# A change to a kernel

A Trainium2 kernel in Tile for eight cores. Each change is traced through the code before it is run; then its result is given, and at the end why.

## The inputs

From the reference program:

~~~python
kernel_name = 'mk_adj_resnorm_d2_adj_128_ddecc1'
def setup_float32(seed: int = 0):
    np.random.seed(seed)
    _w = jnp.asarray
    def _rec_inputs():
        import jax
        import jax.numpy as jnp
        _gk = jax.random.key(0)
        x = -0.0005207 + 1.001 * jax.random.normal(jax.random.fold_in(_gk, 1), (3327, 128), jnp.float32)
        _a = jax.random.bernoulli(jax.random.fold_in(_gk, 2), 0.00120228, (3327, 3327))
        _a = jnp.logical_or(_a, jnp.eye(3327, dtype=bool))
        _af = _a.astype(jnp.float32)
        _af = _af * jax.random.uniform(jax.random.fold_in(_gk, 3), (3327, 3327), jnp.float32, 0.05, 1)
        adj = _af
        return x, adj
    x, adj = _rec_inputs()
    def _L0_gnn_setup():
        import jax, jax.numpy as jnp
        import numpy as np
        N = 16384
        IN_DIM = 128
        OUT_DIM = 128
        def _message(X, A, W):
            deg = jnp.sum(A, axis=1, keepdims=True)
            A_norm = A / jnp.where(deg > 0, deg, 1.0)
            return A_norm @ X @ W
        key = jax.random.key(0)
        k1, k2, k3, k4 = jax.random.split(key, 4)
        X = jax.random.normal(k1, (N, IN_DIM), dtype=jnp.float32)
        A = jax.random.uniform(k2, (N, N), dtype=jnp.float32)
        W_in = jax.random.normal(k3, (IN_DIM, OUT_DIM), dtype=jnp.float32) / np.sqrt(IN_DIM)
        W_out = jax.random.normal(k4, (IN_DIM, OUT_DIM), dtype=jnp.float32) / np.sqrt(IN_DIM)
        return {'X': X, 'A': A, 'W_in': W_in, 'W_out': W_out}
    _L0_gnn_all = _L0_gnn_setup()
    _L0_gnn_in = {k: v for k, v in _L0_gnn_all.items() if k in ('W_in', 'W_out', )}
    del _L0_gnn_all
    def _L1_gnn_setup():
        import jax, jax.numpy as jnp
        import numpy as np
        N = 1024
        D = 128
        H = 8
        key = jax.random.key(0)
        ks = jax.random.split(key, 7)
        s = (D * H) ** (-0.5)
        return {'x': jax.random.normal(ks[0], (N, D), dtype=jnp.float32), 'spatial_encoding': jax.random.normal(ks[1], (N, N), dtype=jnp.float32), 'edge_encoding': jax.random.normal(ks[2], (N, N), dtype=jnp.float32), 'Wq': jax.random.normal(ks[3], (D * H, D), dtype=jnp.float32) * s, 'Wk': jax.random.normal(ks[4], (D * H, D), dtype=jnp.float32) * s, 'Wv': jax.random.normal(ks[5], (D * H, D), dtype=jnp.float32) * s, 'Wo': jax.random.normal(ks[6], (D, D * H), dtype=jnp.float32) * s}
    _L1_gnn_all = _L1_gnn_setup()
    _L1_gnn_in = {k: v for k, v in _L1_gnn_all.items() if k in ('Wq', 'Wk', 'Wv', 'Wo', )}
    del _L1_gnn_all
    return {
        "x": x,
        "adj": adj,
        "L0_gnn_W_in": _L0_gnn_in["W_in"],
        "L0_gnn_W_out": _L0_gnn_in["W_out"],
        "L1_gnn_Wq": _L1_gnn_in["Wq"],
        "L1_gnn_Wk": _L1_gnn_in["Wk"],
        "L1_gnn_Wv": _L1_gnn_in["Wv"],
        "L1_gnn_Wo": _L1_gnn_in["Wo"],
    }
def setup_inputs():
    return {k: jnp.asarray(v).astype(jnp.bfloat16) for k, v in setup_float32(0).items()}
~~~

## The kernel

This version passes the check below. Parts that the changes do not touch are left out, as marked.

~~~python
import math
from contextlib import ExitStack
import concourse.bass as bass
from concourse import mybir
from concourse.masks import make_identity
BF = mybir.dt.bfloat16
F32 = mybir.dt.float32
ACT = mybir.ActivationFunctionType
ALU = mybir.AluOpType
N = 3327
D = 128
NT = 26
RW = 416
EPS = 1e-5
SCALE = float(D) ** -0.5
GROUPS = [list(range(8))]
CHUNKS = [(0, 4), (4, 4), (8, 4), (12, 4), (16, 4), (20, 4), (24, 2)]
HR = [(0, 105), (105, 104), (209, 104), (313, 104)]
FR = [(0, 104), (104, 104), (208, 104), (312, 105)]
HEAD_ELEMS = N * 8
BASE = 1024
FLAT = 428032
SAFE = (30.0 / (1.02 * D * SCALE)) ** 2
BMAX = math.exp(40.0)
def input_shard_spec():
    return {}
def kernel(tc, ins, outs):
# ... lines 28 to 39 left out
    with ExitStack() as st:
        cst = st.enter_context(tc.tile_pool(name="cst", bufs=1))
        dram = st.enter_context(tc.tile_pool(name="dram", bufs=1, space=bass.MemoryType.DRAM))
        qd = dram.tile([FLAT], BF, name="qd")
        kd = dram.tile([FLAT], BF, name="kd")
        vd = dram.tile([FLAT], BF, name="vd")
        od = dram.tile([2 * FLAT], BF, name="od")
        bg = [dram.tile([8, 128, NT * 16 * n], BF, name=f"bg{k}") for k, (_, n) in enumerate(CHUNKS)]
        bnd_in = dram.tile([1024], F32, name="bnd_in")
        bnd_out = dram.tile([8 * 1024], F32, name="bnd_out")
        identb = cst.tile([128, 128], BF, name="identb")
        identf = cst.tile([128, 128], F32, name="identf")
        x1f = cst.tile([105, 4, D], F32, name="x1f")
        woT = cst.tile([128, 8, D], BF, name="woT")
        wTb = cst.tile([128, NT * 128], BF, name="wTb")
        wT = wTb[:, 0:3072].rearrange("p (a b) -> p a b", a=3)
        xT = cst.tile([128, 417], BF, name="xT")
        mhalf = cst.tile([128, 4], F32, name="mhalf")
        mineb = cst.tile([128, NT * 416], BF, name="mineb")
        mine = [mineb[:, NT * 16 * c0:NT * 16 * (c0 + n)].rearrange("p (t c) -> p t c", t=NT) for c0, n in CHUNKS]
        wsq = cst.tile([128, 2], F32, name="wsq")
        bext = cst.tile([128, 2, 8], F32, name="bext")
        nc.vector.memset(bext[:], 1.0)
        rng = cst.tile([128, 1456], BF, name="rng")
        x1b = cst.tile([105, 4, D], BF, name="x1b")
        mv = cst.tile([105, 4, 2], F32, name="mv")
        ve = cst.tile([105, 4], F32, name="ve")
        rstd = cst.tile([105, 4], F32, name="rstd")
        z = rng[0:105, 0:1024].bitcast(F32).rearrange("p (f c) -> p f c", f=4)
        unsafe = cst.tile([1, 1], mybir.dt.int32, name="unsafe")
        vaug = [cst.tile([128, NT, 4, 32], BF, name=f"vaug{i}") for i in range(2)]
        kpad = cst.tile([128, NT, 4, 32], BF, name="kpad")
        qpad = cst.tile([128, NT, 4, 32], BF, name="qpad")
        kt = [cst.tile([128, NT * 128], BF, name=f"kt{i}") for i in range(2)]
        qt = [cst.tile([128, NT * 128], BF, name=f"qt{i}") for i in range(2)]
        head = ExitStack()
        hp = head.enter_context(tc.tile_pool(name="hp", bufs=1))
        hps = head.enter_context(tc.tile_pool(name="hps", bufs=1, space=bass.MemoryType.PSUM))
        ar = [hp.tile([105, NT * 128], BF, name=f"ar{a}") for a in range(4)]
        aw = hp.tile([128, NT, 418], BF, name="aw")
        xs = hp.tile([128, NT, D + 1], BF, name="xs")
        w0 = hp.tile([128, 2, D], BF, name="w0")
        wnat = hp.tile([128, 3, 8, D], BF, name="wnat")
        warm = hp.tile([128, 512], BF, name="warm")
        at = hp.tile([128, NT, 417], BF, name="at")
        xr = hp.tile([105, 4, D], BF, name="xr")
        onec = hp.tile([128, 1], BF, name="onec")
        ones4 = hp.tile([128, 4], BF, name="ones4")
# ... lines 88 to 129 left out
        py0 = hps.tile([108, 3, D + 1], F32, name="py")
        wps = hps.tile([128, 512], F32, name="mm")
        pw0 = hps.tile([128, 512], F32, name="pw0")
        pw = [None] + [hps.tile([128, 512], F32, name=f"pw{i}") for i in range(1, 4)]
        for i in range(20):
            nc.tensor.matmul(wps[:], lhsT=warm[:, 0:128], rhs=warm[:], start=True, stop=True)
        yi = hp.tile([128, 417], BF, name="yi")
        yo_w = hp.tile([128, 418], BF, name="yo_w")
        yo = hp.tile([128, 417], BF, name="yo")
# ... lines 139 to 141 left out
        def wt_transpose(i, eng=None):
            pt = hps.tile([128, 1024], BF, name="tr", bufs=2) if i < 2 else hps.tile([128, 1024], BF, name="pw3")
            for b in range(8):
                nc.tensor.transpose(pt[:, b * 128:(b + 1) * 128], wnat[:, i, b, :], identb[:])
            dst, src = wT[:, i, :].rearrange("c (j h) -> c h j", h=8), pt[:].rearrange("c (h j) -> c h j", h=8)
            if eng is None:
                nc.scalar.copy(out=dst, in_=src)
            else:
                eng.tensor_copy(out=dst, in_=src)
        nc.gpsimd.memset(kpad[:], 0.0)
        def inv_deg(ps, n, R):
            m = hp.tile([109, 3, 2], F32, name="dm", bufs=5)
            nc.vector.tensor_scalar(out=m[0:R, 0:n, 0:1], in0=ps[0:R, 0:n, D:D + 1], scalar1=0.0, scalar2=None, op0=ALU.is_le)
            nc.vector.scalar_tensor_tensor(out=m[0:R, 0:n, 1:2], in0=ps[0:R, 0:n, D:D + 1], scalar=0.0, in1=m[0:R, 0:n, 0:1], op0=ALU.max, op1=ALU.add)
            nc.vector.reciprocal(m[0:R, 0:n, 1:2], m[0:R, 0:n, 1:2])
            return m
        def scaled(ps, i, m, R):
            yn = hp.tile([109, D], BF, name="yn", bufs=8)
            nc.vector.tensor_scalar(out=yn[0:R, :], in0=ps[0:R, i, 0:D], scalar1=m[0:R, i, 1:2], scalar2=None, op0=ALU.mult)
            return yn
        def at_block(a, dve=(), gs=(0, 1, 2), banks=("tr", "tr", "tr")):
            l0, R = HR[a]
            for gi in gs:
                t0, tn = ((0, 9), (9, 9), (18, 8))[gi]
                pt = hps.tile([128, 9, 106], BF, name=banks[gi], bufs=2 if banks[gi] == "tr" else 1)
                for t in range(tn):
                    nc.tensor.transpose(pt[:, t, 0:R], ar[a][0:R, bass.ds(t0 + t, 128, step=NT)], identb[0:R, 0:R])
                if gi in dve:
                    nc.vector.tensor_copy(out=at[:, t0:t0 + tn, l0:l0 + R], in_=pt[:, 0:tn, 0:R])
                else:
                    nc.scalar.copy(out=at[:, t0:t0 + tn, l0:l0 + R], in_=pt[:, 0:tn, 0:R])
        def in_block(a, ts=range(NT)):
            l0, R = HR[a]
            dst = py0[0:R, 0, :] if a == 0 else pyb[0:R, a - 1, :]
            for t in ts:
                nc.tensor.matmul(dst, lhsT=at[:, t, l0:l0 + R], rhs=xs[:, t, :], start=(t == 0), stop=(t == NT - 1))
        def in_flip(a, yn):
            l0, R = HR[a]
            pt = hps.tile([128, 9, 106], BF, name=("tr", "mm", "pw0", "pw2")[a], bufs=1 if a else 2)
            nc.tensor.transpose(pt[:, 0, 0:R], yn[0:R, :], identb[0:R, 0:R])
            nc.vector.tensor_copy(out=yi[:, l0:l0 + R], in_=pt[:, 0, 0:R])
        FW = [(0, 109), (109, 103), (212, 103), (315, 103)]
        def out_block(i, ts):
            l0, R = FW[i]
            for t in ts:
                nc.tensor.matmul((pw0 if i == 0 else pw[i])[0:R, 0:D + 1], lhsT=aw[:, t, l0:l0 + R], rhs=xs[:, t, :], start=(t == 0), stop=(t == NT - 1))
        def out_flip(i, yn):
            l0, R = FW[i]
            pt = hps.tile([128, 9, 110], BF, name="tr", bufs=2)
            nc.tensor.transpose(pt[:, 0, 0:R], yn[0:R, :], identb[0:R, 0:R])
            nc.vector.tensor_copy(out=yo_w[:, l0:l0 + R], in_=pt[:, 0, 0:R])
        def ln_stats(fs):
            ln_sums(fs, ln_mm(fs))
        def ln_mm(fs):
            pzs = []
            pz3 = hps.tile([128, 3, D], F32, name="pw1") if len(fs) > 1 else None
            for f in fs:
                l0, R = HR[f]
                pz = hps.tile([128, 512], F32, name="mm") if f == 0 else pz3[:, f - 1, :]
                nc.tensor.matmul(pz[0:R, 0:D], lhsT=yi[:, l0:l0 + R], rhs=w0[:, 0, :], start=True, stop=False)
                nc.tensor.matmul(pz[0:R, 0:D], lhsT=yo[:, l0:l0 + R], rhs=w0[:, 1, :], start=False, stop=True)
                pzs.append(pz)
            return pzs
        def ln_sums(fs, pzs):
            bss = []
            for f, pz in zip(fs, pzs):
                R = HR[f][1]
                nc.vector.tensor_tensor(out=z[0:R, f, :], in0=pz[0:R, 0:D], in1=xr[0:R, f, :], op=ALU.add)
            for f in fs:
                R = HR[f][1]
                bs = hp.tile([105, 6], F32, name="bs", bufs=4)
                nc.vector.bn_stats(out=bs[0:R, :], in_=z[0:R, f, :])
                bss.append(bs)
            for f, bs in zip(fs, bss):
                R = HR[f][1]
                nc.vector.bn_aggr(out=mv[0:R, f, :], in_=bs[0:R, :])
        def ln_rstd(f0, f1):
            nc.vector.tensor_scalar(out=ve[:, f0:f1], in0=mv[:, f0:f1, 1], scalar1=EPS, scalar2=None, op0=ALU.add)
            nc.gpsimd.tensor_tensor(out=rstd[:, f0:f1], in0=ve[:, f0:f1], in1=mhalf[0:105, f0:f1], op=ALU.pow)
        def ln_x1(f):
            l0, R = HR[f]
            nc.vector.tensor_scalar(out=x1b[0:R, f, :], in0=z[0:R, f, :], scalar1=mv[0:R, f, 0:1], scalar2=rstd[0:R, f:f + 1],
                                    op0=ALU.subtract, op1=ALU.mult)
        def ln_xt(f):
            l0, R = HR[f]
            pt = hps.tile([128, 1024], BF, name="pw0")
            nc.tensor.transpose(pt[:, 0:R], x1b[0:R, f, :], identb[0:R, 0:R])
            nc.vector.tensor_copy(out=xT[:, l0:l0 + R], in_=pt[:, 0:R])
        def make_mine(k):
            c0, n = CHUNKS[k]
            nc.scalar.activation(out=mine[k].rearrange("p a (t b) -> p a t b", b=16),
                                 in_=at[:, :, 1:417].rearrange("p a (b t) -> p a t b", t=NT)[:, :, c0:c0 + n, :], func=ACT.Exp, scale=2.0)
        def qkv_dma(f, i, sb):
            l0, R = HR[f]
            dst = (qd, kd, vd)[i]
            nc.sync.dma_start(out=dst[bass.ds(pid * 128 + l0 * 1024, R * 1024)].rearrange("(p f) -> p f", f=1024), in_=sb[0:R, :])
        def dview(t, hg, parts, p0, elems, o=0):
            return bass.AP(t[:].tensor, t[:].offset + BASE + HEAD_ELEMS * 4 * hg + 208 * p0 + o, [[208, parts], [HEAD_ELEMS, 4], [1, elems]])
        def qkv_first(i, eng=None):
            l0, R = HR[0]
            sb = hp.tile([105, 1024], BF, name="qkvsb", bufs=3)
            for h in range(2):
                pz = hps.tile([128, 512], F32, name=("mm", "pw0")[h])
                nc.tensor.matmul(pz[0:R, :], lhsT=xT[:, l0:l0 + R], rhs=wT[:, i, h * 512:(h + 1) * 512], start=True, stop=True)
                if eng is None:
                    nc.vector.tensor_copy(out=sb[0:R, h * 512:(h + 1) * 512], in_=pz[0:R, :])
                else:
                    nc.scalar.copy(out=sb[0:R, h * 512:(h + 1) * 512], in_=pz[0:R, :])
            qkv_dma(0, i, sb)
        mk3 = cst.tile([1, 2], BF, name="mk3")
        kvc = [cst.tile([128, 4, 208], BF, name=f"kvc{i}") for i in range(3)]
        def fill_v(hg, eng=nc.gpsimd):
            src = kvc[2][:].rearrange("p r (t h) -> p r t h", h=8)
            for p1, t0, t1 in ((128, 0, NT - 1), (127, NT - 1, NT)):
                eng.tensor_copy(out=vaug[hg % 2][0:p1, t0:t1, :, 0:8].rearrange("p t r h -> p r t h"), in_=src[0:p1, :, t0:t1, :])
        def pad_kq(t0, t1, eng=nc.vector):
            for dst, src in ((kpad, kvc[0]), (qpad, kvc[1])):
                eng.tensor_copy(out=dst[:, t0:t1, :, 0:8].rearrange("p t r h -> p r t h"),
                                in_=src[:].rearrange("p r (t h) -> p r t h", h=8)[:, :, t0:t1, :])
        def load_kqv(hg):
            for i, src in enumerate((kd, qd, vd) if hg else (kd, qd)):
                nc.sync.dma_start(out=kvc[i][:], in_=dview(src, hg, 128, 0, 208))
            if hg == 0:
                pad_kq(0, 4)
            else:
                pad_kq(0, NT, nc.gpsimd)
            if hg > 0:
                fill_v(hg)
        def transpose_kq(hg, is_q, t0, pool=None):
            src = qpad if is_q else kpad
            n = min(4, NT - t0)
            pt = hps.tile([128, 1024], BF, name="tr", bufs=2) if pool else ps.tile([128, 1024], BF, name="acc")
            for t in range(n):
                nc.tensor.transpose(pt[:, t * 128:(t + 1) * 128], src[:, t0 + t, :, :].rearrange("p r h -> p (r h)"), identb[:])
            if is_q:
                nc.vector.tensor_copy(
                    out=qt[hg % 2][:, t0 * 128:(t0 + n) * 128].rearrange("p (r t b) -> p t r b", r=8, t=n),
                    in_=pt[:, 0:n * 128].rearrange("p (t r b) -> p t r b", t=n, r=8))
            else:
                nc.vector.tensor_copy(out=kt[hg % 2][:, t0 * 128:(t0 + n) * 128], in_=pt[:, 0:n * 128])
        order = tc.manual_schedule(engines={mybir.EngineType.PE, mybir.EngineType.DVE, mybir.EngineType.Activation, mybir.EngineType.Pool})
        order.__enter__()
        q0 = pw0[:, 0:D + 1].unsqueeze(1)
        sq = hp.tile([128, 1024], F32, name="sq")
# ... lines 286 to 290 left out
        for i in range(2):
            nc.scalar.activation(out=sq[:], in_=wnat[:, i, :, :].rearrange("p a b -> p (a b)"), func=ACT.Square, accum_out=wsq[:, i:i + 1])
        for t0, t1 in ((0, 7), (7, 14), (14, 20)):
            for i in range(4):
# ... lines 295 to 307 left out
        ms = [hp.tile([109, 3, 2], F32, name="dm", bufs=5) for _ in range(3)]
# ... lines 309 to 322 left out
        pyb = hps.tile([108, 3, D + 1], F32, name="py")
# ... lines 324 to 343 left out
        nc.vector.tensor_scalar(out=ve[:, 1:4], in0=mv[:, 1:4, 1], scalar1=EPS, scalar2=None, op0=ALU.add)
        nc.sync.dma_start(out=kvc[2][:], in_=dview(vd, 0, 128, 0, 208))
        order.__exit__(None, None, None)
        nc.gpsimd.memset(vaug[1][:], 0.0)
        nc.gpsimd.memset(vaug[1][:, 0:NT - 1, :, 8:9], 1.0)
        nc.gpsimd.affine_select(out=vaug[1][:, NT - 1, :, 8:9].rearrange("p r h -> p (r h)"), in_=ones4[:], compare_op=ALU.is_ge, fill=0.0,
                                base=126, pattern=[[0, 4]], channel_multiplier=-1)
        nc.gpsimd.dma_start(out=od[0:512].unsqueeze(0), in_=warm[0:1, :])
        nc.gpsimd.dma_start(out=od[512:1024].unsqueeze(0), in_=warm[0:1, :])
        nc.gpsimd.dma_start(out=od[FLAT - 1152:FLAT - 640].unsqueeze(0), in_=warm[0:1, :])
        nc.gpsimd.dma_start(out=od[FLAT - 640:FLAT - 128].unsqueeze(0), in_=warm[0:1, :])
        make_identity(nc, identf[:])
        head.close()
        main = ExitStack()
        mp = main.enter_context(tc.tile_pool(name="mp", bufs=1, reuse_waits="tile"))
        ps = main.enter_context(tc.tile_pool(name="ps", bufs=2, space=bass.MemoryType.PSUM, reuse_waits="tile"))
        flag = {}
        def wo_load():
            flag["wo"] = mp.tile([128, 1024], BF, name="orow")
            with tc.issue_after(flag["sp"].ins):
                nc.sync.dma_start(out=flag["wo"][:], in_=ins["L1_gnn_Wo"][:, :])
        def wo_flip():
            pt = ps.tile([128, 1024], BF, name="acc")
            for b in range(8):
                nc.tensor.transpose(pt[:, b * 128:(b + 1) * 128], flag["wo"][:, b * 128:(b + 1) * 128], identb[:])
            nc.vector.tensor_copy(out=woT[:], in_=pt[:].rearrange("p (b c) -> p b c", b=8))
        def b_range(k, j):
            op = (ALU.max, ALU.min)[j]
            src = mine[k].rearrange("p t c -> p (t c)")
            o = 0
            n = NT * 16 * CHUNKS[k][1]
            for _ in range(3):
                n //= 2
                nc.vector.tensor_tensor(out=rng[:, o:o + n], in0=src[:, 0:n], in1=src[:, n:2 * n], op=op)
                src = rng[:, o:o + n]
                o += n
            nc.vector.tensor_reduce(out=bext[:, j, k:k + 1], in_=src, op=op, axis=mybir.AxisListType.X)
        def weigh():
            bm = mp.tile([128, 4], F32, name="bm")
            nc.vector.tensor_reduce(out=bm[:, 0:1], in_=bext[:, 0, :], op=ALU.max, axis=mybir.AxisListType.X)
            nc.vector.tensor_reduce(out=bm[:, 1:2], in_=bext[:, 1, :], op=ALU.min, axis=mybir.AxisListType.X)
            nc.vector.reciprocal(bm[:, 2:3], bm[:, 1:2])
            nc.vector.tensor_tensor(out=bm[:, 3:4], in0=bm[:, 0:1], in1=bm[:, 2:3], op=ALU.max)
            flag["bm"] = bm
        def weigh2():
            bm = flag["bm"]
            pt = ps.tile([128, 512], F32, name="acc")
            for i in range(2):
                nc.tensor.transpose(pt[0:1, i * 128:(i + 1) * 128], wsq[:, i:i + 1], identf[:])
            nc.tensor.transpose(pt[0:1, 256:384], bm[:, 3:4], identf[:])
            wm = mp.tile([1, 8], F32, name="wm")
            nc.vector.tensor_reduce(out=wm[0:1, 0:3], in_=pt[0:1, 0:384].rearrange("p (a b) -> p a b", a=3), op=ALU.max, axis=mybir.AxisListType.X)
            nc.vector.tensor_tensor(out=wm[0:1, 3:4], in0=wm[0:1, 0:1], in1=wm[0:1, 1:2], op=ALU.mult)
            nc.vector.tensor_scalar(out=wm[0:1, 4:5], in0=wm[0:1, 3:4], scalar1=SAFE, scalar2=None, op0=ALU.is_le)
            nc.vector.tensor_scalar(out=wm[0:1, 5:6], in0=wm[0:1, 2:3], scalar1=BMAX, scalar2=None, op0=ALU.is_le)
            nc.vector.tensor_tensor(out=wm[0:1, 6:7], in0=wm[0:1, 4:5], in1=wm[0:1, 5:6], op=ALU.mult)
            fl = mp.tile([128, 64], BF, name="fl")
            fall = mp.tile([128, 8, 64], BF, name="fall")
            nc.vector.memset(fl[:], 1.0)
            nc.vector.tensor_copy(out=fl[0:1, 0:1], in_=wm[0:1, 6:7])
            with tc.collective(replica_groups=GROUPS, shared_outs=[fall[:]], sems=1) as cc:
                inc = cc.remote_dma_broadcast_einops(fall[:], fl[:], remote_sem=cc.sems[0], repeat="R p f -> S p R f")
                cc.wait_inc(cc.sems[0], inc, acquire=[fall[:]])
            flag["all"] = fall
        def settle():
            wm = mp.tile([1, 8], F32, name="wm")
            nc.vector.tensor_reduce(out=wm[0:1, 0:1], in_=flag["all"][0:1, :, 0], op=ALU.min, axis=mybir.AxisListType.X)
            nc.vector.tensor_scalar(out=unsafe[:], in0=wm[0:1, 0:1], scalar1=-1.0, scalar2=1.0, op0=ALU.mult, op1=ALU.add)
        def exact_softmax():
            sf = mineb[:, 0:2 * NT * 128].bitcast(F32)
            ab = mineb[:, 2 * NT * 128:3 * NT * 128]
            kT = wTb
            kst = mp.tile([128, 208], BF, name="x_k")
            vst = mp.tile([128, 208], BF, name="x_v")
            qst = mp.tile([128, 8], BF, name="x_q")
            qT = mp.tile([8, 128], BF, name="x_qT")
            sm = mp.tile([128, 4], F32, name="x_sm")
            ob = mp.tile([128, 8], BF, name="x_o")
            zr = mp.tile([128, 1024], BF, name="orow")
            po = ps.tile([128, 512], F32, name="acc")
            nc.vector.memset(zr[0:1, :], 0.0)
            nc.sync.dma_start(out=od[FLAT:FLAT + 1024].unsqueeze(0), in_=zr[0:1, :])
            nc.sync.dma_start(out=od[2 * FLAT - 1152:2 * FLAT - 128].unsqueeze(0), in_=zr[0:1, :])
            with tc.For_i(0, 16, 1) as h:
                base = h * HEAD_ELEMS + BASE
                nc.sync.dma_start(out=kst[:], in_=kd[bass.ds(base, 128 * 208)].rearrange("(p f) -> p f", f=208))
                nc.sync.dma_start(out=vst[:], in_=vd[bass.ds(base, 128 * 208)].rearrange("(p f) -> p f", f=208))
                for t0 in range(0, NT, 8):
                    n = min(8, NT - t0)
                    pt = ps.tile([128, 1024], BF, name="sc")
                    for t in range(n):
                        nc.tensor.transpose(pt[0:8, t * 128:(t + 1) * 128], kst[:, (t0 + t) * 8:(t0 + t + 1) * 8], identb[:])
                    nc.vector.tensor_copy(out=kT[0:8, t0 * 128:(t0 + n) * 128], in_=pt[0:8, 0:n * 128])
                with tc.For_i(0, NT, 1) as nt:
                    n0 = nc.s_assert_within(nt * 128 - nt // 25, 0, N - 128, skip_runtime_bounds_check_because="nt is in range(26)")
                    nc.sync.dma_start(out=qst[:], in_=qd[bass.ds(base + n0 * 8, 1024)].rearrange("(p f) -> p f", f=8))
                    nc.vector.memset(ab[:, N:N + 1], -30000.0)
                    nc.sync.dma_start(out=ab[:, 0:N], in_=adj[bass.ds(n0, 128), :])
                    pt = ps.tile([128, 1024], BF, name="sc")
                    nc.tensor.transpose(pt[0:8, 0:128], qst[:], identb[:])
                    nc.vector.tensor_copy(out=qT[:], in_=pt[0:8, 0:128])
                    av = ab.rearrange("n (p t) -> n t p", t=NT)
                    for c0 in range(0, 7, 3):
                        sc = ps.tile([128, 3, 512], F32, name="sc")
                        for c in range(c0, min(c0 + 3, 7)):
                            w = 512 if c < 6 else 256
                            nc.tensor.matmul(sc[:, c - c0, 0:w], lhsT=qT[:], rhs=kT[0:8, c * 512:c * 512 + w], start=True, stop=True)
                            nc.vector.scalar_tensor_tensor(
                                out=sf[:, c * 512:c * 512 + w].rearrange("n (t p) -> n t p", p=128),
                                in0=sc[:, c - c0, 0:w].rearrange("n (t p) -> n t p", p=128), scalar=0.5 * SCALE,
                                in1=av[:, 4 * c:4 * c + w // 128, :], op0=ALU.mult, op1=ALU.add)
                    nc.vector.tensor_reduce(out=sm[:, 0:1], in_=sf, op=ALU.max, axis=mybir.AxisListType.X)
                    nc.vector.tensor_scalar(out=sm[:, 1:2], in0=sm[:, 0:1], scalar1=-2.0, scalar2=None, op0=ALU.mult)
                    nc.scalar.activation(out=ab, in_=sf, func=ACT.Exp, scale=2.0, bias=sm[:, 1:2], accum_out=sm[:, 2:3])
                    for t in range(NT):
                        pt = ps.tile([128, 3072], BF, name="sc")
                        nc.tensor.transpose(pt[:, 0:128], ab[:, t * 128:(t + 1) * 128], identb[:])
                        eT = mp.tile([128, 128], BF, name="x_eT", bufs=2)
                        nc.vector.tensor_copy(out=eT[:], in_=pt[:, 0:128])
                        nc.tensor.matmul(po[:, 0:8], lhsT=eT[:], rhs=vst[:, t * 8:(t + 1) * 8], start=(t == 0), stop=(t == NT - 1))
                    nc.vector.reciprocal(sm[:, 3:4], sm[:, 2:3])
                    nc.vector.tensor_scalar(out=ob[:], in0=po[:, 0:8], scalar1=sm[:, 3:4], scalar2=None, op0=ALU.mult)
                    nc.sync.dma_start(out=od[bass.ds(FLAT + base + n0 * 8, 1024)].rearrange("(p f) -> p f", f=8), in_=ob[:])
        def guard():
            flag["v"] = nc.values_load(unsafe[0:1, 0:1], min_val=0, max_val=1,
                                       skip_runtime_bounds_check_because="unsafe is one minus a comparison result")
            with tc.If(flag["v"] > 0):
                exact_softmax()
        qsb = {}
        def qkv_task(f, i, h):
            l0, R = HR[f]
            if h == 0:
                qsb[(f, i)] = mp.tile([105, 1024], BF, name="qkvsb", bufs=2)
            sb = qsb[(f, i)]
            pz = ps.tile([128, 512], F32, name="acc")
            nc.tensor.matmul(pz[0:R, :], lhsT=xT[:, l0:l0 + R], rhs=wT[:, i, h * 512:(h + 1) * 512], start=True, stop=True)
            nc.vector.tensor_copy(out=sb[0:R, h * 512:(h + 1) * 512], in_=pz[0:R, :])
            if h == 1:
                qkv_dma(f, i, sb)
        tasks = []
        urgent = []
        slots = []
        for hg in range(4):
            for k in range(7):
                if k < 6:
                    for t in range(NT):
                        for r in range(4):
                            slots.append((hg, k, t, r))
                else:
                    for t in range(0, NT, 2):
                        for r in range(4):
                            slots.append((hg, k, t, r))
        bch = {}
        accs = {}
        ops = {}
        def get_b(hg, k):
            if (hg, k) not in bch:
                w = 16 * CHUNKS[k][1]
                b = mp.tile([128, 8, NT * w], BF, name="bch", bufs=2, padded_shape=None) if False else mp.tile([128, 8, NT * 64], BF, name="bch", bufs=2)
                for r in range(0, 8, 2):
                    nc.sync.dma_start(out=b[:, r:r + 2, 0:NT * w], in_=bg[k][r:r + 2, :, :].rearrange("r p f -> p r f"))
                bch[(hg, k)] = b[:, :, 0:NT * w].rearrange("p r (t c) -> p r t c", c=w)
            return bch[(hg, k)]
        def final_rows(f):
            l0, R = FR[f]
            env = {}
            def f1():
                orow = mp.tile([128, 1024], BF, name="orow")
                nc.sync.dma_start(out=orow[0:R, :], in_=od[bass.ds(pid * 128 + flag["v"] * FLAT + l0 * 1024, R * 1024)].rearrange("(p f) -> p f", f=1024))
                env["orow"] = orow
            def f2():
                orow = env["orow"]
                pt = ps.tile([128, 8, 128], BF, name="acc")
                for b in range(8):
                    nc.tensor.transpose(pt[:, b, 0:R], orow[0:R, b * 128:(b + 1) * 128], identb[0:R, 0:R])
                oT = mp.tile([128, 8, 105], BF, name="oT")
                nc.vector.tensor_copy(out=oT[:, 0:4, 0:R], in_=pt[:, 0:4, 0:R])
                nc.vector.tensor_copy(out=oT[:, 4:8, 0:R], in_=pt[:, 4:8, 0:R])
                env["oT"] = oT
            def f3():
                oT = env["oT"]
                pp = ps.tile([128, 512], F32, name="acc")
                for b in range(8):
                    nc.tensor.matmul(pp[0:R, 0:D], lhsT=oT[:, b, 0:R], rhs=woT[:, b, :], start=(b == 0), stop=(b == 7))
                z2 = mp.tile([105, D], F32, name="z2")
                nc.vector.tensor_tensor(out=z2[0:R, :], in0=pp[0:R, 0:D], in1=x1f[0:R, f, :], op=ALU.add)
                if f == 0:
                    b0 = mp.tile([1, 1024], F32, name="b0")
                    nc.vector.memset(b0[:], 0.0)
                    nc.vector.tensor_copy(out=b0[0:1, 0:D], in_=pp[0:1, 0:D])
                    nc.sync.dma_start(out=bnd_in[:].unsqueeze(0), in_=b0[:])
                    with tc.collective(replica_groups=GROUPS, shared_outs=[bnd_out[:]], sems=1) as cc:
                        inc = cc.remote_dma_broadcast_einops(bnd_out[:], bnd_in[:], remote_sem=cc.sems[0], repeat="R c -> S (R c)")
                        cc.wait_inc(cc.sems[0], inc, acquire=[bnd_out[:]])
                env["z2"] = z2
            def f4():
                z2 = env["z2"]
                bs = mp.tile([105, 6], F32, name="bs2")
                mv2 = mp.tile([105, 2], F32, name="mv2")
                ve2 = mp.tile([105, 1], F32, name="ve2")
                rs2 = mp.tile([105, 1], F32, name="rs2")
                nc.vector.bn_stats(out=bs[0:R, :], in_=z2[0:R, :])
                nc.vector.bn_aggr(out=mv2[0:R, :], in_=bs[0:R, :])
                nc.vector.tensor_scalar(out=ve2[0:R, :], in0=mv2[0:R, 1:2], scalar1=EPS, scalar2=None, op0=ALU.add)
                nc.gpsimd.tensor_tensor(out=rs2[0:R, :], in0=ve2[0:R, :], in1=mhalf[0:R, 0:1], op=ALU.pow)
                y = mp.tile([128, D], BF, name="y", bufs=2)
                nc.gpsimd.memset(y[:], 0.0)
                nc.vector.tensor_scalar(out=y[0:R, :], in0=z2[0:R, :], scalar1=mv2[0:R, 0:1], scalar2=rs2[0:R, :], op0=ALU.subtract, op1=ALU.mult)
                ev = mp.tile([128, 8, D], BF, name="ev", bufs=2)
                with tc.collective(replica_groups=GROUPS, shared_outs=[ev[:]], sems=1) as cc:
                    inc = cc.remote_dma_broadcast_einops(ev[:], y[:], remote_sem=cc.sems[0], repeat="R p f -> S p R f")
                    cc.wait_inc(cc.sems[0], inc, acquire=[ev[:]])
                lo = 1 if f == 0 else 0
                hi = R - 1 if f == 3 else R
                g0 = l0 + lo - 1
                dst = bass.AP(out[:, :].tensor, out[:, :].offset + g0 * D, [[D, hi - lo], [RW * D, 8], [1, D]])
                nc.sync.dma_start(out=dst, in_=ev[lo:hi, :, :])
                if f == 3:
                    dst = bass.AP(out[:, :].tensor, out[:, :].offset + (RW - 1) * D, [[D, 1], [RW * D, 7], [1, D]])
                    nc.scalar.dma_start(out=dst, in_=ev[R - 1:R, 0:7, :])
            return [f1, f2, f3, f4]
        nb = mp.tile([105, D], F32, name="nb")
        nc.gpsimd.memset(nb[:], 0.0)
        def load_nb():
            nc.sync.dma_start(out=nb[104:105, :], in_=bnd_out[bass.ds(nxt * 1024, D)].unsqueeze(0))
        def add_nb():
            nc.vector.tensor_tensor(out=x1f[0:105, 3, :], in0=x1f[0:105, 3, :], in1=nb[0:105, :], op=ALU.add)
        def finish_chunk(hg, k):
            c0, n = CHUNKS[k]
            w = 128 * n
            acc = accs.pop((hg, k))
            if hg not in ops:
                ops[hg] = mp.tile([128, 4, NT, 8], BF, name="op", bufs=2)
            op = ops[hg]
            oa = mp.tile([128, 512], F32, name="oa")
            nc.vector.tensor_copy(out=oa[:, 0:w].rearrange("p (t r b) -> p r t b", t=n, r=8),
                                  in_=acc[:, 0:w].rearrange("p (r t b) -> p r t b", r=8, t=n))
            def t1():
                pt = ps.tile([128, 4, 4, 32], F32, name="acc")
                for tt in range(n):
                    nc.tensor.transpose(pt[:, tt, :, :].rearrange("p r h -> p (r h)"), oa[:, tt * 128:(tt + 1) * 128], identf[:])
                rc = mp.tile([128, 4, 4, 1], F32, name="rc")
                nc.vector.reciprocal(rc[:, 0:n], pt[:, 0:n, :, 8:9])
                nc.vector.tensor_tensor(out=op[:, :, c0:c0 + n, :].rearrange("p r t h -> p t r h"), in0=pt[:, 0:n, :, 0:8],
                                        in1=rc[:, 0:n].broadcast_to((128, n, 4, 8)), op=ALU.mult)
                if k == 5:
                    nc.sync.dma_start(out=dview(od, hg, 128, 0, 192), in_=op[:, :, 0:24, :].rearrange("p r t h -> p r (t h)"))
                if k == 6:
                    nc.sync.dma_start(out=dview(od, hg, 127, 0, 16, 192), in_=op[0:127, :, 24:26, :].rearrange("p r t h -> p r (t h)"))
                    nc.sync.dma_start(out=dview(od, hg, 1, 127, 8, 192), in_=op[127:128, :, 24, :])
            urgent.append((t1, 3))
            if k == 6:
                f1, f2, f3, f4 = final_rows(hg)
                urgent.extend([(f1, 5), (f2, 3), (f3, 3), (f4, 3)])
                if hg == 1:
                    urgent.extend([(load_nb, 6), (add_nb, 3)])
        bch0 = mp.tile([128, 8, NT * 64], BF, name="bch", bufs=2)
        bch[(0, 0)] = bch0[:].rearrange("p r (t c) -> p r t c", c=64)
        with tc.collective(replica_groups=GROUPS, shared_outs=[bch0[:]], sems=1) as cc:
            ready = [i for i in nc.cur_bb.bb.instructions if i.engine == mybir.EngineType.Pool and "RemoteDMA" in type(i).__name__][-1]
            with tc.issue_after(ready):
                m = nc.gpsimd.tensor_copy(out=mk3[0:1, 0:1], in_=kvc[1][0:1, 0, 0:1])
            with tc.issue_after(m.ins):
                inc = cc.remote_dma_broadcast_einops(
                    bch0[:], mine[0].rearrange("p t c -> p (t c)"), remote_sem=cc.sems[0], repeat="R p f -> S p R f")
            cc.wait_inc(cc.sems[0], inc, acquire=[bch0[:]])
        sent = [i for i in nc.cur_bb.bb.instructions if i.engine == mybir.EngineType.Pool][-1]
        with tc.issue_after(sent):
            nc.gpsimd.tensor_tensor(out=rstd[:, 1:4], in0=ve[:, 1:4], in1=mhalf[0:105, 1:4], op=ALU.pow)
        def store_piece0():
            for r in range(0, 8, 2):
                nc.sync.dma_start(out=bg[0][r:r + 2, :, :].rearrange("r p f -> p r f"), in_=bch0[:, r:r + 2, :])
        mk = mp.tile([1, 8], F32, name="mk")
        def marked(i, fn):
            nc.vector.memset(mk[0:1, i:i + 1], 0.0)
            m = nc.gpsimd.tensor_copy(out=mk2[0:1, i:i + 1], in_=mk[0:1, i:i + 1])
            with tc.issue_after(m.ins):
                fn()
        mk2 = mp.tile([1, 8], F32, name="mk2")
        def send_piece(k):
            with tc.collective(replica_groups=GROUPS, shared_outs=[bg[k][:]], sems=1) as cc:
                inc = cc.remote_dma_broadcast_einops(
                    bg[k][:], mine[k].rearrange("p t c -> p (t c)"), remote_sem=cc.sems[0], repeat="R p f -> S R p f")
                cc.wait_inc(cc.sems[0], inc, acquire=[bg[k][:]])
        for t0 in range(4, NT, 4):
            tasks.append((lambda t0=t0: transpose_kq(0, False, t0), 1))
        tasks[5] = (tasks[5][0], 12)
        for t0 in range(4, NT, 4):
            tasks.append((lambda t0=t0: transpose_kq(0, True, t0), 3))
        tasks.insert(8, (lambda: late_x1(), 6))
        tasks.insert(9, (lambda: late_ln(), 2))
        for f in (1, 2, 3):
            for i in (1, 0, 2):
                for h in range(2):
                    tasks.append((lambda f=f, i=i, h=h: qkv_task(f, i, h), 3))
        def queue_hg(hg):
            tasks.append((lambda: load_kqv(hg), 8))
            if hg == 1:
                tasks.append((wo_flip, 3))
                for k in range(7):
                    for j in range(2):
                        tasks.append((lambda k=k, j=j: b_range(k, j), 3))
                tasks.extend([(weigh, 4), (weigh2, 3)])
            for t0, is_q in [(0, False), (0, True)] + [(t, False) for t in range(4, NT, 4)] + [(t, True) for t in range(4, NT, 4)]:
                tasks.append((lambda is_q=is_q, t0=t0: transpose_kq(hg, is_q, t0), 3))
        tasks.insert(12, (wo_load, 1))
        queue_hg(1)
        ns = len(slots)
        nu = (ns + 2) // 3
        nq = ns // 4
        first_unit = {}
        for i, (hg, k, t, r) in enumerate(slots):
            first_unit.setdefault((hg, k), i // 3)
        ets = {}
        state = {"m": 0, "p": 0}
        def et_of(s):
            return ets[s // 12], s % 12
        def qk_unit(u):
            us = slots[3 * u:3 * u + 3]
            if (3 * u) % 12 == 0:
                ets[3 * u // 12] = mp.tile([128, 12, 512], BF, name="et", bufs=3)
            et, o = et_of(3 * u)
            sc = ps.tile([128, 3, 512], F32, name="sc")
            for i, (hg, k, t, r) in enumerate(us):
                c0, n = CHUNKS[k]
                w = 128 * n
                for j in range(512 // w):
                    nc.tensor.matmul(sc[:, i, j * w:(j + 1) * w],
                                     lhsT=kt[hg % 2][32 * r:32 * r + 8, (t + j) * 128:(t + j + 1) * 128],
                                     rhs=qt[hg % 2][32 * r:32 * r + 8, c0 * 128:c0 * 128 + w], start=True, stop=True)
            nc.scalar.activation(out=et[:, o:o + len(us), :], in_=sc[:, 0:len(us), :], func=ACT.Exp, scale=SCALE)
        def mult_quad(q):
            hg, k, t, _ = slots[4 * q]
            et, o = et_of(4 * q)
            c0, n = CHUNKS[k]
            w = 128 * n
            b = get_b(hg, k)
            for j in range(512 // w):
                e = et[:, o:o + 4, j * w:(j + 1) * w].rearrange("p h (r c) -> p h r c", r=8)
                bb = b[:, :, t + j, :].unsqueeze(1).broadcast_to((128, 4, 8, 16 * n))
                nc.vector.tensor_tensor(out=e, in0=e, in1=bb, op=ALU.mult)
        def pv_quad(q):
            hg, k, t, _ = slots[4 * q]
            et, o = et_of(4 * q)
            c0, n = CHUNKS[k]
            w = 128 * n
            if t == 0:
                accs[(hg, k)] = ps.tile([128, 512], F32, name="acc")
            for j in range(512 // w):
                for r in range(4):
                    nc.tensor.matmul(accs[(hg, k)][32 * r:32 * r + 32, 0:w], lhsT=vaug[hg % 2][:, t + j, r, :],
                                     rhs=et[:, o + r, j * w:(j + 1) * w], start=(t + j == 0), stop=(t + j == NT - 1),
                                     skip_group_check=True)
            if t + 512 // w == NT:
                finish_chunk(hg, k)
                if k == 0 and hg in (1, 2):
                    queue_hg(hg + 1)
                return True
            return False
        def late_x1():
            for f in range(1, 4):
                l0, R = HR[f]
                nc.vector.tensor_scalar(out=x1b[0:R, f, :], in0=z[0:R, f, :], scalar1=mv[0:R, f, 0:1], scalar2=rstd[0:R, f:f + 1],
                                        op0=ALU.subtract, op1=ALU.mult)
        def late_ln():
            pt = ps.tile([128, 1024], BF, name="acc")
            for f in range(1, 4):
                R = HR[f][1]
                nc.tensor.transpose(pt[:, f * 128:f * 128 + R], x1b[0:R, f, :], identb[0:R, 0:R])
            for f in range(1, 4):
                l0, R = HR[f]
                nc.vector.tensor_copy(out=xT[:, l0:l0 + R], in_=pt[:, f * 128:f * 128 + R])
            for f, (l0, R) in enumerate(HR):
                nc.gpsimd.tensor_scalar(out=z[0:R, f, :], in0=z[0:R, f, :], scalar1=mv[0:R, f, 0:1], scalar2=rstd[0:R, f:f + 1],
                                        op0=ALU.subtract, op1=ALU.mult)
            for f, (l0, R) in enumerate(FR):
                done = 0
                while done < R:
                    li = l0 + done
                    hf = [i for i, (a0, ra) in enumerate(HR) if a0 <= li < a0 + ra][0]
                    hp0 = li - HR[hf][0]
                    n = min(R - done, HR[hf][1] - hp0)
                    flag["sp"] = nc.sync.dma_start(out=x1f[done:done + n, f, :], in_=z[hp0:hp0 + n, hf, :])
                    done += n
        nexttask = 0
        sends = (11, 44, 78, 112, 146, 180)
        with tc.manual_schedule(engines={mybir.EngineType.PE, mybir.EngineType.DVE, mybir.EngineType.Activation}):
            for u in range(nu + 8):
                if u < nu:
                    qk_unit(u)
                if u == 212:
                    settle()
                if u == 215:
                    guard()
                if u == 24:
                    store_piece0()
                if u in sends:
                    k = sends.index(u) + 1
                    marked(k, lambda: send_piece(k))
                nxt_u = u + 20
                if nxt_u < nu:
                    hgk = slots[3 * nxt_u][0:2]
                    if first_unit[hgk] <= nxt_u - 0 and u > 20:
                        get_b(*hgk)
                while u >= 7 and state["m"] < nq and (4 * state["m"] + 3) // 3 <= u and (u > 7 or state["m"] < 3):
                    mult_quad(state["m"])
                    state["m"] += 1
                    if state["m"] == 3:
                        fill_v(0, nc.vector)
                lag = max(5, 9 - max(0, u - 16) // 4) if u < nu - 8 else 2
                if 206 <= u < 236:
                    lag = min(8, 5 + (235 - u) // 3)
                while state["p"] < nq and (4 * state["p"] + 3) // 3 <= u - lag:
                    if pv_quad(state["p"]):
                        nexttask = max(nexttask, u + 5)
                    state["p"] += 1
                if u >= nexttask and (urgent or tasks) and u < nu:
                    fn, wt = (urgent or tasks).pop(0)
                    fn()
                    nexttask = u + wt
            urgent.pop(0)[0]()
            urgent.pop(0)[0]()
            wps = ps.tile([128, 3, 512], F32, name="sc")
            for i in range(15):
                nc.tensor.matmul(wps[:, 0, :], lhsT=kt[0][:, 0:128], rhs=kt[0][:, 0:512], start=True, stop=True)
            while urgent or tasks:
                (urgent or tasks).pop(0)[0]()
        main.close()
~~~

## The check

Each version is built for the chip and then run in the instruction-level simulator with its race detector on. The run must end, and the outputs must be finite and agree with the reference within bounds. A version can fail by a data race, a semaphore race, a deadlock, NaN or inf, wrong values, a read of memory that it has not written, or a refusal by the build. The simulator fills memory that was never written with NaN and refuses most reads of bytes that still belong to an earlier tile. Tile gives a tile its slot at its first write; tiles of one tag take their slots in the order in which the code first writes them, while other ready work may be reordered; a deadlock over slots is found when the kernel is built.

## Change 1, to the kernel above

~~~diff
--- before.py
+++ after.py
@@ -421,6 +421,8 @@
             ob = mp.tile([128, 8], BF, name="x_o")
             zr = mp.tile([128, 1024], BF, name="orow")
             po = ps.tile([128, 512], F32, name="acc")
+            sc = ps.tile([128, 3, 512], F32, name="sc")
+            pt = sc[:, 0, :].bitcast(BF)
             nc.vector.memset(zr[0:1, :], 0.0)
             nc.sync.dma_start(out=od[FLAT:FLAT + 1024].unsqueeze(0), in_=zr[0:1, :])
             nc.sync.dma_start(out=od[2 * FLAT - 1152:2 * FLAT - 128].unsqueeze(0), in_=zr[0:1, :])
@@ -430,7 +432,6 @@
                 nc.sync.dma_start(out=vst[:], in_=vd[bass.ds(base, 128 * 208)].rearrange("(p f) -> p f", f=208))
                 for t0 in range(0, NT, 8):
                     n = min(8, NT - t0)
-                    pt = ps.tile([128, 1024], BF, name="sc")
                     for t in range(n):
                         nc.tensor.transpose(pt[0:8, t * 128:(t + 1) * 128], kst[:, (t0 + t) * 8:(t0 + t + 1) * 8], identb[:])
                     nc.vector.tensor_copy(out=kT[0:8, t0 * 128:(t0 + n) * 128], in_=pt[0:8, 0:n * 128])
@@ -439,12 +440,10 @@
                     nc.sync.dma_start(out=qst[:], in_=qd[bass.ds(base + n0 * 8, 1024)].rearrange("(p f) -> p f", f=8))
                     nc.vector.memset(ab[:, N:N + 1], -30000.0)
                     nc.sync.dma_start(out=ab[:, 0:N], in_=adj[bass.ds(n0, 128), :])
-                    pt = ps.tile([128, 1024], BF, name="sc")
                     nc.tensor.transpose(pt[0:8, 0:128], qst[:], identb[:])
                     nc.vector.tensor_copy(out=qT[:], in_=pt[0:8, 0:128])
                     av = ab.rearrange("n (p t) -> n t p", t=NT)
                     for c0 in range(0, 7, 3):
-                        sc = ps.tile([128, 3, 512], F32, name="sc")
                         for c in range(c0, min(c0 + 3, 7)):
                             w = 512 if c < 6 else 256
                             nc.tensor.matmul(sc[:, c - c0, 0:w], lhsT=qT[:], rhs=kT[0:8, c * 512:c * 512 + w], start=True, stop=True)
@@ -456,7 +455,6 @@
                     nc.vector.tensor_scalar(out=sm[:, 1:2], in0=sm[:, 0:1], scalar1=-2.0, scalar2=None, op0=ALU.mult)
                     nc.scalar.activation(out=ab, in_=sf, func=ACT.Exp, scale=2.0, bias=sm[:, 1:2], accum_out=sm[:, 2:3])
                     for t in range(NT):
-                        pt = ps.tile([128, 3072], BF, name="sc")
                         nc.tensor.transpose(pt[:, 0:128], ab[:, t * 128:(t + 1) * 128], identb[:])
                         eT = mp.tile([128, 128], BF, name="x_eT", bufs=2)
                         nc.vector.tensor_copy(out=eT[:], in_=pt[:, 0:128])
@@ -590,7 +588,7 @@
                     nc.sync.dma_start(out=dview(od, hg, 128, 0, 192), in_=op[:, :, 0:24, :].rearrange("p r t h -> p r (t h)"))
                 if k == 6:
                     nc.sync.dma_start(out=dview(od, hg, 127, 0, 16, 192), in_=op[0:127, :, 24:26, :].rearrange("p r t h -> p r (t h)"))
-                    nc.sync.dma_start(out=dview(od, hg, 1, 127, 8, 192), in_=op[127:128, :, 24, :])
+                    (nc.scalar if hg == 3 else nc.sync).dma_start(out=dview(od, hg, 1, 127, 8, 192), in_=op[127:128, :, 24, :])
             urgent.append((t1, 3))
             if k == 6:
                 f1, f2, f3, f4 = final_rows(hg)
@@ -658,7 +656,8 @@
         state = {"m": 0, "p": 0}
         def et_of(s):
             return ets[s // 12], s % 12
-        def qk_unit(u):
+        scs = {}
+        def qk_mm(u):
             us = slots[3 * u:3 * u + 3]
             if (3 * u) % 12 == 0:
                 ets[3 * u // 12] = mp.tile([128, 12, 512], BF, name="et", bufs=3)
@@ -671,7 +670,11 @@
                     nc.tensor.matmul(sc[:, i, j * w:(j + 1) * w],
                                      lhsT=kt[hg % 2][32 * r:32 * r + 8, (t + j) * 128:(t + j + 1) * 128],
                                      rhs=qt[hg % 2][32 * r:32 * r + 8, c0 * 128:c0 * 128 + w], start=True, stop=True)
-            nc.scalar.activation(out=et[:, o:o + len(us), :], in_=sc[:, 0:len(us), :], func=ACT.Exp, scale=SCALE)
+            scs[u] = sc
+        def qk_exp(u):
+            n = len(slots[3 * u:3 * u + 3])
+            et, o = et_of(3 * u)
+            nc.scalar.activation(out=et[:, o:o + n, :], in_=scs.pop(u)[:, 0:n, :], func=ACT.Exp, scale=SCALE)
         def mult_quad(q):
             hg, k, t, _ = slots[4 * q]
             et, o = et_of(4 * q)
@@ -730,10 +733,13 @@
         with tc.manual_schedule(engines={mybir.EngineType.PE, mybir.EngineType.DVE, mybir.EngineType.Activation}):
             for u in range(nu + 8):
                 if u < nu:
-                    qk_unit(u)
+                    if u not in scs:
+                        qk_mm(u)
+                    qk_exp(u)
                 if u == 212:
                     settle()
                 if u == 215:
+                    qk_mm(216)
                     guard()
                 if u == 24:
                     store_piece0()
@@ -745,7 +751,7 @@
                     hgk = slots[3 * nxt_u][0:2]
                     if first_unit[hgk] <= nxt_u - 0 and u > 20:
                         get_b(*hgk)
-                while u >= 7 and state["m"] < nq and (4 * state["m"] + 3) // 3 <= u and (u > 7 or state["m"] < 3):
+                while u >= 7 and state["m"] < nq and (4 * state["m"] + 3) // 3 <= u - (u == 214) and (u > 7 or state["m"] < 3):
                     mult_quad(state["m"])
                     state["m"] += 1
                     if state["m"] == 3:
~~~

### Trace

1. Hunks in order.
 - In `exact_softmax`, one `sc = ps.tile([128, 3, 512], F32, name="sc")` and its view `pt = sc[:, 0, :].bitcast(BF)` are made ahead of the loops, and four inner `ps.tile(..., name="sc")` calls go.
 - In `finish_chunk`, the last `od` row of group 3 moves from the sync queue to the scalar queue.
 - `qk_unit` splits into `qk_mm` (PE) and `qk_exp` (ACT), joined by the dict `scs`.
 - In the main loop, `qk_mm(216)` runs at u = 215 just ahead of `guard()`.
 - The multiply loop's limit drops by one at u == 214.

2. Names. `qk_unit` was called only in the main loop, which now calls `qk_mm` and `qk_exp`. `scs[u] = sc` is set at the end of `qk_mm`, and `qk_exp` pops it. For u = 0 the key is missing, so matmuls then exp run as before. At u = 215, `qk_mm(215)`, `qk_exp(215)`, `qk_mm(216)` run. At u = 216 the key exists, so only `qk_exp(216)` runs. At u = 217 both run again. The slot count is 4 × (6·104 + 52) = 2704 and nu = 902, so unit 901 has one slot; `qk_exp` recomputes `n` = 1 from the same slice. No unit is skipped or doubled.

3. `sc` slots around the guard. The pool has two slots of three banks. With `acc` at two of one bank, that makes 8 banks, unchanged. Unit 214 holds X, 215 holds Y. `qk_mm(216)` takes X once exp(214) has read it. The tile in the If is next in first-write order and needs Y, freed by `qk_exp(215)`, which ACT issues ahead of the If. Can the If wait on exp(216), which stands after it? Only if it needed a second `sc` slot; it now makes exactly one tile, and no `name="sc"` call is left inside its loops. Unit 217 comes after the If and takes the slot the If's tile gives back, or X after exp(216). No cycle here.

4. `et` slots. 3·216 = 648 is a multiple of 12, so `qk_mm(216)` now calls `mp.tile(..., name="et", bufs=3)` for ets[54] one step early. Does this take a slot too soon? A slot goes at first write, which is `qk_exp(216)`. That write needs ets[51] (slots 612–623, quads 153–155) read out by `pv_quad`. At u = 215 the lag is min(8, 5 + 20//3) = 8, and quad 155 has 623//3 = 207 ≤ 207, so its matmuls are issued at u = 215 after the guard. They precede exp(216) in code, and PE does not wait on exp(216) to reach them. Closed, with the matmuls of 216 touching only PSUM.

5. Operands of `qk_mm(216)`. Slots 648–650 are group 0, k = 6, w = 256. They read kt[0] and qt[0], filled by the group 0 transposes long before. `exact_softmax` writes `wTb` and `mineb`, not kt or qt, and not X. The result in X therefore survives across the branch, as the open `acc` of (0, 5) does: quad 155 is its last and is still pending at the guard. That leaves one `acc` slot for `po`, as in the earlier version.

6. The shared tile in the branch. `sc[:, 0, :]` is 512 fp32, 2048 bytes, so `pt` is [128, 1024] bf16 in one bank. Largest index: n = 8 gives 8·128 = 1024, which fits; for t0 = 24, n = 2. The `t` loop uses `pt[:, 0:128]`. Every transpose output is bf16 like its input, with an even count of 128 at a 4-byte boundary, so under the Trainium skill's page on PSUM each element lands at its own address. VectorE may read bf16 from PSUM.

7. Written before read, in the branch. `kT` copy reads `pt[0:8, 0:n*128]`, just transposed. The `qT` copy reads `pt[0:8, 0:128]`, just transposed from `qst`. For c0 = 0, 3 and 6, matmuls write `sc[:, 0..2, 0:w]`, and the `scalar_tensor_tensor` reads the same `w` columns (256 at c = 6). The matmuls have start=True, so bits left in bank 0 do not add. `po` accumulates over 26 matmuls in an `acc` bank; the transposes go to bank 0 of `sc`, so they cannot clear its bits.

8. Is the order of reuse kept when one tile replaces several? c = 3 overwrites the bank DVE read at c = 0; transpose t + 1 overwrites what the `eT` copy t reads. These are write-after-read pairs on one tile, through a view of it, and Tile traces accesses and emits the semaphores. PE order is transpose t, matmul t, transpose t + 1; the copy t waits on transpose t alone plus an `eT` buffer. No loop of waits. Across iterations of both `For_i` loops the back edge is a full barrier.

9. A tile made outside the loops whose first write is in the `h` loop and which is used again in the `nt` loop: `vst` has that shape already (DMA in `h`, read in `nt`), and `po` is made outside and first written within. Since `sc` is rewritten before each read in every iteration, no content has to be carried over a back edge.

10. The multiply limit. At u = 214 the limit is 213, holding back quad 160 (643//3 = 214). At u = 215 quads 160 and 161 (647//3 = 215) both run after the guard. Their exps, up to unit 215, are issued. Their pv comes at about u = 222 with the lag of 8, so `pv_quad` never overtakes `mult_quad`. The mask piece of (0, 6) stays held until its last multiply, and this one-step delay is on DVE only. The branch does not touch `et` or `bch`.

11. The scalar-queue store. `op[127:128, :, 24, :]` is [1, 4, 8] in SBUF and the destination is DRAM, legal for ACT. It goes out in the drain after the loop (`urgent` needs u < nu), after all exps, so ACT holds nothing that DVE's multiply needs. Can `f1` read `od` early? Two queues do not order each other, and even one queue would not, by the Trainium skill's DMA page; the order must be a completion semaphore. `od` is a Tile DRAM tile, so the load in `f1` depends on this write whichever queue issues it.

12. `ln_sums` and the other omitted parts do not decide any of this. Weighing: nothing found stands. The riskiest access is the If's `sc` tile while unit 216 holds the other slot; it is closed by `qk_exp(215)` standing before `guard()` and by the single `sc` allocation. The forecast is a pass, with a small remainder for how the build treats the long-lived PSUM tile inside nested loops.

Verdict before the run: it passes the check (chance of passing: 89 in 100).

### Result

The version passed the check.

## Why change 1 passed

A near version deadlocked:

~~~text
concourse.bass_interp.DeadlockException: Deadlock detected!
Tile y_8707 (needed by I-8708, InstMemset from kernel.py::550) is waiting for a slot of tag 'y' (without tag= or offset=, a tile's tag is its name) of pool 'mp' (bufs=2); all of that tag's slots are held by y_3927, y_6319.
Tile sc_3226 (needed by I-3200, BassTileConditionalBlock from kernel.py::470) is waiting for a slot of tag 'sc' (without tag= or offset=, a tile's tag is its name) of pool 'ps' (bufs=2); only 1 of that tag's slots is held (by sc_3186), but this control-flow block can't start until as many are free as its body uses.
[cut]
~~~

From that version to this one:

~~~diff
--- before.py
+++ after.py
@@ -422,4 +422,6 @@
             zr = mp.tile([128, 1024], BF, name="orow")
             po = ps.tile([128, 512], F32, name="acc")
+            sc = ps.tile([128, 3, 512], F32, name="sc")
+            pt = sc[:, 0, :].bitcast(BF)
             nc.vector.memset(zr[0:1, :], 0.0)
             nc.sync.dma_start(out=od[FLAT:FLAT + 1024].unsqueeze(0), in_=zr[0:1, :])
@@ -431,5 +433,4 @@
                 for t0 in range(0, NT, 8):
                     n = min(8, NT - t0)
-                    pt = ps.tile([128, 1024], BF, name="sc")
                     for t in range(n):
                         nc.tensor.transpose(pt[0:8, t * 128:(t + 1) * 128], kst[:, (t0 + t) * 8:(t0 + t + 1) * 8], identb[:])
@@ -440,10 +441,8 @@
                     nc.vector.memset(ab[:, N:N + 1], -30000.0)
                     nc.sync.dma_start(out=ab[:, 0:N], in_=adj[bass.ds(n0, 128), :])
-                    pt = ps.tile([128, 1024], BF, name="sc")
                     nc.tensor.transpose(pt[0:8, 0:128], qst[:], identb[:])
                     nc.vector.tensor_copy(out=qT[:], in_=pt[0:8, 0:128])
                     av = ab.rearrange("n (p t) -> n t p", t=NT)
                     for c0 in range(0, 7, 3):
-                        sc = ps.tile([128, 3, 512], F32, name="sc")
                         for c in range(c0, min(c0 + 3, 7)):
                             w = 512 if c < 6 else 256
@@ -457,5 +456,4 @@
                     nc.scalar.activation(out=ab, in_=sf, func=ACT.Exp, scale=2.0, bias=sm[:, 1:2], accum_out=sm[:, 2:3])
                     for t in range(NT):
-                        pt = ps.tile([128, 3072], BF, name="sc")
                         nc.tensor.transpose(pt[:, 0:128], ab[:, t * 128:(t + 1) * 128], identb[:])
                         eT = mp.tile([128, 128], BF, name="x_eT", bufs=2)
~~~

The place that could most easily break is the `If` at u = 215. `qk_mm(216)` runs before `guard()` and fills one of the two `sc` slots; its only reader, `qk_exp(216)`, follows the `If` in the manual order, where ACT takes part in the branch. So one slot cannot come free until the branch is past.

The other slot is freed by `qk_exp(215)`, issued ahead of the `If`. The body must therefore need just one. `sc = ps.tile([128, 3, 512], F32, name="sc")`, made once before the loops, and `pt = sc[:, 0, :].bitcast(BF)` keep it at one.

The near version made its `name="sc"` tiles by four calls inside the loops, rotating through both slots. The rule comes from its message: the block "can't start until as many are free as its body uses". One of the two slots was held by sc_3186, so the body wanted two. The holder is unit 216's tile by the printed order, since no other `sc` tile written ahead of the `If` has its reader behind it; the block waited for `qk_exp(216)`, which waited behind the block. The `y` line in the message is likely a consequence, since later work could not go on.

The kernel before the change kept the two-slot body safe by issuing the whole of unit 216 after `guard()`. Sharing the tile is sound because each read follows a fresh write of the same columns, and Tile orders the reuse.

On a chip. No chip run of this version is shown, and a pass in the simulator leaves that open.

The trace in hindsight. The forecast was right. Step 3 decided it: one body tile, Y freed by `qk_exp(215)`, and exp(216) needed only if the body wanted a second slot. Its test was conditional; the near version's message confirms that a block waits for all the slots its body uses. One remark is false and decides nothing: step 12 counts `ln_sums` among the omitted parts. Recounted: 2704 slots, 902 units, quad 155 at lag 8 giving 623//3 = 207, and 6 + 2 = 8 banks all agree. The result settles step 12's doubt about a PSUM tile kept across nested loops, as far as the check goes. The lines of `ln_sums` are printed in full and unchanged, and no step rests on them.

To carry over. When work is hoisted ahead of a Tile `If` and its consumer stays behind it, count the slots of each tag that the `If` body uses and check that as many can come free without that consumer.
